# Order of the tensor-engine steps within a tile of the layer-1 linear-attention stage (output projection, query transpose, running sums)

A Trainium2 kernel in raw Bass, reviewed for correctness before it was run.

## The reference

~~~python
import numpy as np
import jax
import jax.numpy as jnp
def _softmax(x, axis=-1):
    return jax.nn.softmax(x, axis=axis)
def _gelu(x):
    return jax.nn.gelu(x, approximate=True)
def _silu(x):
    return jax.nn.silu(x)
def _sigmoid(x):
    return jax.nn.sigmoid(x)
def _layernorm(x, axis=-1, eps=1e-05):
    m = jnp.mean(x, axis=axis, keepdims=True)
    v = jnp.var(x, axis=axis, keepdims=True)
    return (x - m) / jnp.sqrt(v + eps)
def _scatter_add(tgt, idx, src, axis=0):
    return tgt.at[idx].add(src)
def _segment_sum(src, seg, n):
    return jax.ops.segment_sum(src, seg, n)
kernel_name = 'mk_seq_preln_d2_jaxref_r8_b7c2e4'
def setup_inputs(seed: int=0):
    np.random.seed(seed)
    _w = jnp.asarray
    def _L0_attn_setup():
        import jax, jax.numpy as jnp
        import numpy as np
        B, T = (4, 256)
        D_MODEL = 128
        N_HEADS = 8
        HEAD_DIM = 32
        KV_LRANK = 64
        def _orthogonalize_per_head(w):
            chunks = w.reshape(N_HEADS, HEAD_DIM, D_MODEL)
            def ns(m):
                A = m @ m.T
                Bm = 1.5 * jnp.eye(HEAD_DIM, dtype=m.dtype) - 0.5 * A
                return Bm @ m
            return jax.vmap(ns)(chunks).reshape(w.shape)
        key = jax.random.key(seed)
        ks = jax.random.split(key, 6)
        def lin(k, out_dim, in_dim):
            bound = 1.0 / np.sqrt(in_dim)
            return jax.random.uniform(k, (out_dim, in_dim), jnp.float32, -bound, bound)
        Wq = _orthogonalize_per_head(lin(ks[0], N_HEADS * HEAD_DIM, D_MODEL))
        return {'x': jax.random.normal(ks[1], (B, T, D_MODEL), jnp.float32), 'Wq': Wq, 'Wkv_down': lin(ks[2], KV_LRANK, D_MODEL), 'Wk_up': lin(ks[3], N_HEADS * HEAD_DIM, KV_LRANK), 'Wv_up': lin(ks[4], N_HEADS * HEAD_DIM, KV_LRANK), 'Wo': lin(ks[5], D_MODEL, N_HEADS * HEAD_DIM)}
    _L0_attn_in = _L0_attn_setup()
    def _L0_ffn_setup():
        import jax, jax.numpy as jnp
        import numpy as np
        B, S, D, E, F = (2, 128, 128, 14, 256)
        key = jax.random.key(seed)
        k0, k1, k2, k3 = jax.random.split(key, 4)
        h = jax.random.normal(k0, (B, S, D), jnp.float32)
        gate_w = jax.random.normal(k1, (E, D), jnp.float32) * 0.02
        w1 = jax.random.normal(k2, (E, D, F), jnp.float32) * (1.0 / np.sqrt(D).astype(np.float32))
        b1 = jnp.zeros((E, F), jnp.float32)
        w2 = jax.random.normal(k3, (E, F, D), jnp.float32) * (1.0 / np.sqrt(F).astype(np.float32))
        b2 = jnp.zeros((E, D), jnp.float32)
        return {'h': h, 'gate_w': gate_w, 'w1': w1, 'b1': b1, 'w2': w2, 'b2': b2}
    _L0_ffn_in = _L0_ffn_setup()
    def _L1_attn_setup():
        import jax, jax.numpy as jnp
        import numpy as np
        D_MODEL = 128
        N_HEADS = 16
        HEAD_DIM = D_MODEL // N_HEADS
        EPS = 1e-06
        def _feature_map(t):
            return jax.nn.relu(t) + EPS
        key = jax.random.key(seed)
        ks = jax.random.split(key, 5)
        b, s = (2, 256)
        x = jax.random.normal(ks[0], (b, s, D_MODEL), dtype=jnp.float32)
        scale = 1.0 / np.sqrt(D_MODEL)
        Wq = jax.random.normal(ks[1], (D_MODEL, D_MODEL), dtype=jnp.float32) * scale
        Wk = jax.random.normal(ks[2], (D_MODEL, D_MODEL), dtype=jnp.float32) * scale
        Wv = jax.random.normal(ks[3], (D_MODEL, D_MODEL), dtype=jnp.float32) * scale
        Wo = jax.random.normal(ks[4], (D_MODEL, D_MODEL), dtype=jnp.float32) * scale
        return {'x': x, 'Wq': Wq, 'Wk': Wk, 'Wv': Wv, 'Wo': Wo}
    _L1_attn_in = _L1_attn_setup()
    def _L1_ffn_setup():
        import math
        import jax, jax.numpy as jnp
        import numpy as np
        D_MODEL = 128
        D_FF = 512
        N_EXPERTS = 8
        CAPACITY_FACTOR = 1.25
        L, B = (64, 8)
        def _route(tokens, router_w):
            T = tokens.shape[0]
            E = router_w.shape[0]
            capacity = int(math.ceil(T / E * CAPACITY_FACTOR))
            logits = tokens @ router_w.T
            probs = jax.nn.softmax(logits, axis=-1)
            top1_idx = jnp.argmax(probs, axis=-1)
            top1_prob = jnp.max(probs, axis=-1)
            order = jnp.lexsort((-top1_prob, top1_idx))
            sorted_e = top1_idx[order]
            counts = jnp.bincount(top1_idx, length=E)
            start = jnp.cumsum(counts) - counts
            pos_in_group = jnp.arange(T) - start[sorted_e]
            keep_sorted = pos_in_group < capacity
            keep = jnp.zeros((T,), bool).at[order].set(keep_sorted)
            return jnp.where(keep, top1_idx, 0).astype(jnp.int32)
        key = jax.random.key(seed)
        ks = jax.random.split(key, 6)
        s_in = 1.0 / math.sqrt(D_MODEL)
        s_ff = 1.0 / math.sqrt(D_FF)
        return {'x': jax.random.normal(ks[0], (L, B, D_MODEL), dtype=jnp.float32), 'router_w': jax.random.uniform(ks[1], (N_EXPERTS, D_MODEL), minval=-s_in, maxval=s_in), 'W1': jax.random.uniform(ks[2], (N_EXPERTS, D_MODEL, D_FF), minval=-s_in, maxval=s_in), 'b1': jax.random.uniform(ks[3], (N_EXPERTS, D_FF), minval=-s_in, maxval=s_in), 'W2': jax.random.uniform(ks[4], (N_EXPERTS, D_FF, D_MODEL), minval=-s_ff, maxval=s_ff), 'b2': jax.random.uniform(ks[5], (N_EXPERTS, D_MODEL), minval=-s_ff, maxval=s_ff)}
    _L1_ffn_in = _L1_ffn_setup()
    _d = {'L0_attn_x': _L0_attn_in['x'], 'L0_attn_Wq': _L0_attn_in['Wq'], 'L0_attn_Wkv_down': _L0_attn_in['Wkv_down'], 'L0_attn_Wk_up': _L0_attn_in['Wk_up'], 'L0_attn_Wv_up': _L0_attn_in['Wv_up'], 'L0_attn_Wo': _L0_attn_in['Wo'], 'L0_ffn_gate_w': _L0_ffn_in['gate_w'], 'L0_ffn_w1': _L0_ffn_in['w1'], 'L0_ffn_b1': _L0_ffn_in['b1'], 'L0_ffn_w2': _L0_ffn_in['w2'], 'L0_ffn_b2': _L0_ffn_in['b2'], 'L1_attn_Wq': _L1_attn_in['Wq'], 'L1_attn_Wk': _L1_attn_in['Wk'], 'L1_attn_Wv': _L1_attn_in['Wv'], 'L1_attn_Wo': _L1_attn_in['Wo'], 'L1_ffn_router_w': _L1_ffn_in['router_w'], 'L1_ffn_W1': _L1_ffn_in['W1'], 'L1_ffn_b1': _L1_ffn_in['b1'], 'L1_ffn_W2': _L1_ffn_in['W2'], 'L1_ffn_b2': _L1_ffn_in['b2']}
    _x0 = _d['L0_attn_x']
    _d['L0_attn_x'] = jax.random.normal(jax.random.fold_in(jax.random.key(seed), 1), (8, 1024, 128), dtype=_x0.dtype)
    del _x0
    return _d
def reference(L0_attn_x, L0_attn_Wq, L0_attn_Wkv_down, L0_attn_Wk_up, L0_attn_Wv_up, L0_attn_Wo, L0_ffn_gate_w, L0_ffn_w1, L0_ffn_b1, L0_ffn_w2, L0_ffn_b2, L1_attn_Wq, L1_attn_Wk, L1_attn_Wv, L1_attn_Wo, L1_ffn_router_w, L1_ffn_W1, L1_ffn_b1, L1_ffn_W2, L1_ffn_b2):
    def _L0_attn_ref(x, Wq, Wkv_down, Wk_up, Wv_up, Wo):
        import jax, jax.numpy as jnp
        import numpy as np
        B, T = (4, 256)
        D_MODEL = 128
        N_HEADS = 8
        HEAD_DIM = 32
        KV_LRANK = 64
        def _orthogonalize_per_head(w):
            chunks = w.reshape(N_HEADS, HEAD_DIM, D_MODEL)
            def ns(m):
                A = m @ m.T
                Bm = 1.5 * jnp.eye(HEAD_DIM, dtype=m.dtype) - 0.5 * A
                return Bm @ m
            return jax.vmap(ns)(chunks).reshape(w.shape)
        b, t, _ = x.shape
        q = (x @ Wq.T).reshape(b, t, N_HEADS, HEAD_DIM)
        kv_latent = x @ Wkv_down.T
        k = (kv_latent @ Wk_up.T).reshape(b, t, N_HEADS, HEAD_DIM)
        v = (kv_latent @ Wv_up.T).reshape(b, t, N_HEADS, HEAD_DIM)
        scale = HEAD_DIM ** (-0.5)
        scores = jnp.einsum('bqhd,bkhd->bhqk', q, k) * scale
        attn = jax.nn.softmax(scores, axis=-1)
        out = jnp.einsum('bhqk,bkhd->bqhd', attn, v)
        out = out.reshape(b, t, N_HEADS * HEAD_DIM)
        return out @ Wo.T
    def _L0_ffn_ref(h, gate_w, w1, b1, w2, b2):
        import jax, jax.numpy as jnp
        import numpy as np
        B, S, D, E, F = (2, 128, 128, 14, 256)
        Bb, Ss, Dd = h.shape
        x = h.reshape(Bb * Ss, Dd)
        logits = x @ gate_w.T
        probs = jax.nn.softmax(logits, axis=-1)
        top2_p, top2_i = jax.lax.top_k(probs, 2)
        w = top2_p / jnp.maximum(top2_p.sum(-1, keepdims=True), 1e-10)
        hh = jnp.einsum('nd,edf->nef', x, w1) + b1
        hh = jax.nn.gelu(hh, approximate=False)
        all_out = jnp.einsum('nef,efd->ned', hh, w2) + b2
        n = jnp.arange(x.shape[0])
        out0 = all_out[n, top2_i[:, 0]]
        out1 = all_out[n, top2_i[:, 1]]
        moe_out = w[:, 0:1] * out0 + w[:, 1:2] * out1
        result = jnp.clip(x + moe_out, -100.0, 100.0).reshape(Bb, Ss, Dd)
        return result
    def _L1_attn_ref(x, Wq, Wk, Wv, Wo):
        import jax, jax.numpy as jnp
        import numpy as np
        D_MODEL = 128
        N_HEADS = 16
        HEAD_DIM = D_MODEL // N_HEADS
        EPS = 1e-06
        def _feature_map(t):
            return jax.nn.relu(t) + EPS
        b, s, _ = x.shape
        q = (x @ Wq.T).reshape(b, s, N_HEADS, HEAD_DIM)
        k = (x @ Wk.T).reshape(b, s, N_HEADS, HEAD_DIM)
        v = (x @ Wv.T).reshape(b, s, N_HEADS, HEAD_DIM)
        q = _feature_map(q).transpose(0, 2, 1, 3)
        k = _feature_map(k).transpose(0, 2, 1, 3)
        v = v.transpose(0, 2, 1, 3)
        kv = jnp.einsum('bhsd,bhsm->bhsdm', k, v)
        kv_cum = jnp.cumsum(kv, axis=2)
        out = jnp.einsum('bhsd,bhsdm->bhsm', q, kv_cum)
        k_cum = jnp.cumsum(k, axis=2)
        z = 1.0 / (jnp.einsum('bhsd,bhsd->bhs', q, k_cum) + EPS)
        out = out * z[..., None]
        out = out.transpose(0, 2, 1, 3).reshape(b, s, D_MODEL)
        return out @ Wo.T
    def _L1_ffn_ref(x, router_w, W1, b1, W2, b2):
        import math
        import jax, jax.numpy as jnp
        import numpy as np
        D_MODEL = 128
        D_FF = 512
        N_EXPERTS = 8
        CAPACITY_FACTOR = 1.25
        L, B = (64, 8)
        def _route(tokens, router_w):
            T = tokens.shape[0]
            E = router_w.shape[0]
            capacity = int(math.ceil(T / E * CAPACITY_FACTOR))
            logits = tokens @ router_w.T
            probs = jax.nn.softmax(logits, axis=-1)
            top1_idx = jnp.argmax(probs, axis=-1)
            top1_prob = jnp.max(probs, axis=-1)
            order = jnp.lexsort((-top1_prob, top1_idx))
            sorted_e = top1_idx[order]
            counts = jnp.bincount(top1_idx, length=E)
            start = jnp.cumsum(counts) - counts
            pos_in_group = jnp.arange(T) - start[sorted_e]
            keep_sorted = pos_in_group < capacity
            keep = jnp.zeros((T,), bool).at[order].set(keep_sorted)
            return jnp.where(keep, top1_idx, 0).astype(jnp.int32)
        Lx, Bx, D = x.shape
        T = Lx * Bx
        E = router_w.shape[0]
        tokens = x.reshape(T, D)
        final_e = _route(tokens, router_w)
        out = jnp.zeros_like(tokens)
        for e in range(E):
            h = jax.nn.relu(tokens @ W1[e] + b1[e])
            y = h @ W2[e] + b2[e]
            out = out + jnp.where((final_e == e)[:, None], y, 0.0)
        return out.reshape(Lx, Bx, D)
    x = L0_attn_x
    x = x + _L0_attn_ref(_layernorm(x, axis=-1), L0_attn_Wq, L0_attn_Wkv_down, L0_attn_Wk_up, L0_attn_Wv_up, L0_attn_Wo)
    x = x + _L0_ffn_ref(_layernorm(x, axis=-1), L0_ffn_gate_w, L0_ffn_w1, L0_ffn_b1, L0_ffn_w2, L0_ffn_b2)
    x = x + _L1_attn_ref(_layernorm(x, axis=-1), L1_attn_Wq, L1_attn_Wk, L1_attn_Wv, L1_attn_Wo)
    x = x + _L1_ffn_ref(_layernorm(x, axis=-1), L1_ffn_router_w, L1_ffn_W1, L1_ffn_b1, L1_ffn_W2, L1_ffn_b2)
    return x
_drawn_inputs = setup_inputs
def setup_inputs(seed=0):
    import zlib
    import numpy as np
    out = dict(_drawn_inputs(seed))
    spreads = {'L0_ffn_b1': (0.0, 0.1), 'L0_ffn_b2': (0.0, 0.1)}
    factors = {'L1_ffn_b1': 5.535, 'L1_ffn_b2': 4.466}
    for name, (base, spread) in spreads.items():
        noise = np.random.default_rng([zlib.crc32(name.encode()), seed]).standard_normal(out[name].shape)
        drawn = base * np.exp(spread * noise) if base else spread * noise
        out[name] = jnp.asarray(drawn.astype(out[name].dtype))
    for name, factor in factors.items():
        out[name] = (out[name] * factor).astype(out[name].dtype)
    return out
~~~

## The kernel before

This version passed the check below.

Parts that the change does not touch are left out, as marked.

~~~python
from contextlib import ExitStack
import concourse.bass as bass
from concourse import mybir
F32 = mybir.dt.float32
BF16 = mybir.dt.bfloat16
F16 = mybir.dt.float16
I32 = mybir.dt.int32
U32 = mybir.dt.uint32
ALU = mybir.AluOpType
ACT = mybir.ActivationFunctionType
AX = mybir.AxisListType
P = 128
B, T, D = 8, 1024, 128
NTOK = B * T
TILES = NTOK // P
G = 4
GT = G * P
GROUPS = TILES // G
H0, DH0, LR = 8, 32, 64
HW0 = H0 * DH0
UNITS = B * H0
KT = T // P
HALF = 512
SCALE = float(DH0) ** -0.5
F16_BOUND = 2.0 ** 12
MAX_UNIT = 2.0 ** 14
# ... lines 27 to 30 left out
BT = 256
REGION = NTOK + BT
LN_EPS = 1e-5
FEAT_EPS = 1e-6
# ... lines 35 to 46 left out
def semaphores(ctx, nc, prefix, odd):
# ... lines 48 to 50 left out
    def sem(name):
        held.append(nc.alloc_semaphore(f"{prefix}_{name}", num=next(ids)))
# ... lines 53 to 76 left out
def project(nc, c, X, x_in, w, q2, k2, v0, ESCALE):
    with ExitStack() as ctx:
        def sb(name, shape, dt=F32):
            return ctx.enter_context(nc.sbuf_tensor(name, shape, dt))
# ... lines 81 to 92 left out
        p_xT = ctx.enter_context(nc.psum_tensor("pj_pxT", [P, GT], F32))
        p_lat = ctx.enter_context(nc.psum_tensor("pj_plat", [P, GT], F32))
        p_qk = ctx.enter_context(nc.psum_tensor("pj_pqk", [P, 4, GT], F32))
        p_v = ctx.enter_context(nc.psum_tensor("pj_pv", [P, G, HW0], F32))
# ... lines 97 to 311 left out
SLOTS = 4
TURN = 5
SCORES = 2 * KT
RING = SCORES + 1
SCORE_BANKS = tuple(i % 3 for i in range(SLOTS * SCORES - 4)) + (0, 1, 0, 2)
MAX_BANKS = tuple(i % 3 for i in range(SLOTS * RING))
def last_use(banks, i):
    return next(d for d in range(1, len(banks)) if banks[i - d] == banks[i])
POOL_SUMS = (1, 2, 3, 4, 5)
def attend(nc, c, q2, k2, v0, o0, inv0, W0, w, ESCALE):
    with ExitStack() as ctx:
        def sb(name, shape, dt=F32):
            return ctx.enter_context(nc.sbuf_tensor(name, shape, dt))
        sem = semaphores(ctx, nc, "at", True)
        KA, KB = 3 * DH0, 3 * DH0 + 2
        Q = T // 4
# ... lines 328 to 338 left out
        p_s = [ctx.enter_context(nc.psum_tensor(f"p_s{i}", [P, HALF], F32)) for i in range(3)]
        p_m = [ctx.enter_context(nc.psum_tensor(f"p_m{i}", [P, HALF], F32)) for i in range(3)]
        p_o = [ctx.enter_context(nc.psum_tensor(f"p_o{i}", [P, 2, Q], F32)) for i in range(2)]
# ... lines 342 to 352 left out
        LOADS, LAST = 5, UNITS // SLOTS - 1
# ... lines 354 to 400 left out
        def _(sp):
# ... lines 402 to 407 left out
            W = row_width(F0)
# ... lines 409 to 653 left out
def block_table(nc, dve, c, count, experts, blocks, tabs, done, n0):
# ... lines 655 to 659 left out
    R = NTOK // BT
# ... lines 661 to 702 left out
TAIL_STEPS = 2
def tables(ctx, nc, name, choices, experts):
# ... lines 705 to 708 left out
    tabs = {n: ctx.enter_context(nc.sbuf_tensor(f"{name}_{n}", [P, w], F32)) for n, w in wide.items()}
    tabs["over"] = ctx.enter_context(nc.sbuf_tensor(f"{name}_over", [P, slots, experts - 1], F32))
    for n, w in (("row", blocks), ("expert", blocks), ("tail", experts)):
        tabs[n] = ctx.enter_context(nc.sbuf_tensor(f"{name}_{n}", [P, w], I32))
# ... lines 713 to 721 left out
def route2(nc, c, X, XN, GATE, SLOT, tabs, w, o0, xs):
    with ExitStack() as ctx:
        def sb(name, shape, dt=F32):
            return ctx.enter_context(nc.sbuf_tensor(f"r2_{name}", shape, dt))
        sem = semaphores(ctx, nc, "r2", False)
        def ps(name, shape):
            return ctx.enter_context(nc.psum_tensor(f"r2_{name}", shape, F32))
        R = 4
# ... lines 730 to 999 left out
def experts(nc, c, name, odd, E, F, act_fn, tabs, blocks, surplus, weights, xs, ys, named):
    with ExitStack() as ctx:
        def sb(n, shape, dt=F32):
            return ctx.enter_context(nc.sbuf_tensor(f"{name}_{n}", shape, dt))
        sem = semaphores(ctx, nc, name, odd)
        def ps(n, shape):
            return ctx.enter_context(nc.psum_tensor(f"{name}_{n}", shape, F32))
        AHEAD = 4
        NF, NT = F // P, BT // P
        W = row_width(F)
# ... lines 1010 to 1165 left out
def linear(nc, c, X, XN, GATE, SLOT, BESTP, HOT, W1, w, ys):
    with ExitStack() as ctx:
        def sb(name, shape, dt=F32):
            return ctx.enter_context(nc.sbuf_tensor(f"ln_{name}", shape, dt))
        sem = semaphores(ctx, nc, "ln", False)
        def ps(name, shape):
            return ctx.enter_context(nc.psum_tensor(f"ln_{name}", shape, F32))
# ... lines 1173 to 1194 left out
        S = {n: sem(n) for n in (
            "w_in", "ones", "mask", "x_a", "x_c", "stats_a", "stats_c", "root_a", "root_c",
            "rstd_a", "rstd_c", "xn_a", "xn_c", "pxT_a", "pxT_c", "xT_a", "xT_c", "qkv", "qk", "v", "pqT", "qT",
            "kc", "kv", "st", "raw", "state", "cum", "prev", "prod", "o", "poT", "oT", "y", "kept", "logits", "shift",
            "exp", "passed", "w1_in", "moe", "clip", "den", "num", "sum", "eps", "slots", "gated", "top", "router")}
        rows_in = [sem(f"rows_in{i}") for i in range(2)]
        passed = S["passed"]
        block = ctx.enter_context(nc.Block())
        def after(g, n=1):
            return g[0] + (g[1] + n) // 2, (g[1] + n) % 2
        def number(g):
            return g[0] * 2 + g[1]
        def exists(g):
            return not isinstance(number(g), int) or 0 <= number(g) < GROUPS
        def from_first(eng, name, value):
            if not (isinstance(value, int) and value <= 0):
                eng.wait_ge(S[name], value)
        def next_tile(g, t, n=1):
            return after(g, (t + n) // G), (t + n) % G
        def tile_number(g, t):
            return number(g) * G + t
        def prevs(b, tb):
            return b * (KT - 1) + (tb if tb >= 0 else tb + 1)
        def groups(eng, iteration):
            for g in range(-2, 2):
                iteration((g // 2, g % 2))
            with eng.Fori(0, B - 2) as r:
                for i in range(2):
                    iteration((r + 1, i))
            for g in range(GROUPS - 2, GROUPS + 2):
                iteration((g // 2, g % 2))
        def group_of(T_, g, width=D):
            return T_[:, bass.ds(number(g) * G * width, G * width)].rearrange("p (t d) -> p t d", t=G)
        @block.sync
        def _(sp):
            for dst, src in ((wqkv, w["WqkvT"]), (wo, w["Wo1T"]), (wr, w["routerT"])):
                sp.dma_start(dst[:, :], src).then_inc(S["w_in"], 16)
            W = row_width(F1)
            for e in range(E1):
                sp.dma_start(W1[:, e, 0:W], w["weights1"][e]).then_inc(S["w1_in"], 16)
            sp.dma_start(W1[:, :, W:W + D], w["B2"].unsqueeze(0).broadcast_to([P, E1, D])).then_inc(S["w1_in"], 16)
            sp.wait_ge(S["w_in"], 48)
            sp.wait_ge(S["w1_in"], (E1 + 1) * 16)
        @block.gpsimd
        def _(pool):
            def masked(out, keys, reps):
                nc.gpsimd.memset(out, 1.0).then_inc(S["mask"], 1)
                pool.wait_ge(S["mask"], keys + 1)
                nc.gpsimd.affine_select(out=out, in_=out, compare_op=ALU.is_ge, fill=0.0, base=0,
                                        pattern=[[-DH1, H1], [0, reps]], channel_multiplier=1).then_inc(S["mask"], 1)
                pool.wait_ge(S["mask"], keys + 2)
                nc.gpsimd.affine_select(out=out, in_=out, compare_op=ALU.is_ge, fill=0.0, base=DH1 - 1,
                                        pattern=[[DH1, H1], [0, reps]], channel_multiplier=-1).then_inc(S["mask"], 1)
            masked(own_head[:, 0:D].rearrange("p (h m) -> p h m", h=H1), 0, DH1)
            masked(own_head[:, D:D + H1].rearrange("p (h m) -> p h m", h=H1), 3, 1)
            for i in range(2):
                nc.gpsimd.memset(v1[i][:, D:D + 1], 1.0).then_inc(S["ones"], 1)
            def take_slots(g):
                n, i = number(g), g[1]
                nc.gpsimd.tensor_copy(slot[i][:, :], SLOT[:, bass.ds(n * G * 2, G * 2)]).then_inc(S["slots"], 1)
                apart(pool, S["slots"], n + 1, passed)
                if not (isinstance(n, int) and n < 2):
                    apart(pool, S["moe"], n - 1, passed)
            def gather(g, t):
                i = g[1]
                for n in ((0, 1, 2), (3, 4, 5), (6, 7), ())[t]:
                    pool.indirect_dma_start(rows[i][:, n, :], None, ys[:, :],
                                            bass.IndirectOffsetOnAxis(ap=slot[i][:, n:n + 1], axis=0)).then_inc(rows_in[i], 16)
            def gate(g):
                b, i = g
                n = number(g)
                two = rows[i][:, :, :].rearrange("p (t k) d -> p t k d", k=2)
                apart(pool, rows_in[i], (b + 1) * G * 2 * 16, passed)
                nc.gpsimd.tensor_tensor(rows[i][:, :, :], rows[i][:, :, :],
                                        GATE[:, bass.ds(number(g) * G * 2, G * 2)].unsqueeze(2).broadcast_to([P, G * 2, D]),
                                        ALU.mult).then_inc(S["gated"], 1)
                pool.wait_ge(S["gated"], 2 * n + 1)
                nc.gpsimd.tensor_tensor(two[:, :, 0, :], two[:, :, 0, :], two[:, :, 1, :], ALU.add).then_inc(S["gated"], 1)
                if not (isinstance(n, int) and n == 0):
                    apart(pool, S["x_a"], n, passed)
                apart(pool, S["gated"], 2 * n + 2, passed)
                nc.gpsimd.tensor_tensor(moe[:, :, :], two[:, :, 0, :], group_of(XN, g), ALU.add).then_inc(S["moe"], 1)
            def keep_state(g, t):
                n = tile_number(g, t)
                apart(pool, S["raw"], n + 1, passed)
                if not (isinstance(n, int) and n == 0):
                    apart(pool, S["prev"], prevs(g[0], g[1] * G + t), passed)
                nc.gpsimd.tensor_tensor(state[:, 0:D], raw[:, 0:D], own_head[:, 0:D], ALU.mult).then_inc(S["state"], 1)
                nc.gpsimd.tensor_tensor(state[:, D:D + H1], own_head[:, D:D + H1], raw[:, D:D + 1].broadcast_to([P, H1]), ALU.mult).then_inc(S["state"], 1)
            def outer(g, t):
                n = tile_number(g, t)
                pool.wait_ge(S["v"], n + 1)
                from_first(pool, "cum", n - 1)
                shape = [P, H1, DH1, DH1]
                k = qk[t % 2][:, D:2 * D].rearrange("p (h d) -> p h d", h=H1)
                v = v1[t % 2][:, 0:D].rearrange("p (h m) -> p h m", h=H1)
                nc.gpsimd.tensor_tensor(kv[t % 2][:, 0:KV1].rearrange("p (h m d) -> p h m d", h=H1, m=DH1),
                                        k.unsqueeze(2).broadcast_to(shape), v.unsqueeze(3).broadcast_to(shape),
                                        ALU.mult).then_inc(S["kv"], 1)
            def iteration(g):
                for t in range(G):
                    nxt = next_tile(g, t)
                    if exists(g):
                        keep_state(g, t)
                    if exists(nxt[0]):
                        outer(*nxt)
                    if exists(after(g, 2)):
                        if t == 0:
                            take_slots(after(g, 2))
                        gather(after(g, 2), t)
                        if t == 3:
                            gate(after(g, 2))
            pool.wait_ge(S["mask"], 6)
            pool.sem_inc(passed, 1)
            groups(pool, iteration)
        @block.tensor
        def _(pe):
            def turned(src, done):
                for t in range(G):
                    mm = nc.tensor.transpose(p_T[:, t * P:(t + 1) * P], src[:, t, :], c["ident"][:, :])
                mm.then_inc(done, 1)
            def project_tile(g, t):
                n = tile_number(g, t)
                if t == 0:
                    pe.wait_ge(S["xT_a"], number(g) + 1)
                from_first(pe, "v", n)
                nc.tensor.matmul(p_qkv[:, 0:3 * D], xT["a"][:, t * P:(t + 1) * P], wqkv[:, :], start=True,
                                 stop=True).then_inc(S["qkv"], 1)
            def add_state(g, t):
                n, tb = tile_number(g, t), g[1] * G + t
                pe.wait_ge(S["v"], n + 1)
                from_first(pe, "raw", n)
                nc.tensor.matmul(p_st[:, 0:D + 1], qk[t % 2][:, D:2 * D], v1[t % 2][:, :], start=(tb == 0),
                                 stop=(tb == KT - 1), skip_group_check=True).then_inc(S["st"], 1)
            def turn_q(g, t):
                n = tile_number(g, t)
                from_first(pe, "qT", n)
                nc.tensor.transpose(p_T[:, 0:P], qk[t % 2][:, 0:D], c["ident"][:, :]).then_inc(S["pqT"], 1)
            def sums(g, t):
                n = tile_number(g, t)
                pe.wait_ge(S["kv"], n + 1)
                pe.wait_ge(S["kc"], n + 1)
                from_first(pe, "prod", 2 * n)
                for a in range(3):
                    z = min(512, KV1 + D - a * 512)
                    mm = nc.tensor.matmul(p_cum[:, a, 0:z], c["tri"][:, :], kv[t % 2][:, a * 512:a * 512 + z],
                                          start=True, stop=True)
                mm.then_inc(S["cum"], 1)
            def earlier(g, t):
                n = tile_number(g, t)
                if g[1] * G + t == 0:
                    return
                pe.wait_ge(S["qT"], n + 1)
                pe.wait_ge(S["state"], 2 * n)
                pe.wait_ge(S["o"], n)
                nc.tensor.matmul(p_prev[:, 0:D + H1], qT[t % 2][:, :], state[:, :], start=True,
                                 stop=True).then_inc(S["prev"], 1)
            def turn_output(g):
                n = number(g)
                pe.wait_ge(S["o"], n * G + G)
                pe.wait_ge(S["qT"], min(n * G + G + 1, NTOK // P) if isinstance(n, int) else n * G + G + 1)
                turned(o, S["poT"])
            def output_rows(g):
                n = number(g)
                pe.wait_ge(S["oT"], n + 1)
                from_first(pe, "shift", n)
                for t in range(G):
                    mm = nc.tensor.matmul(p_y[:, t, :], oT[:, t * P:(t + 1) * P], wo[:, :], start=True, stop=True)
                mm.then_inc(S["y"], 1)
            def turn_first(g):
                n = number(g)
                from_first(pe, "qT", n * G - 1)
                pe.wait_ge(S["xn_a"], n + 1)
                turned(xn["a"], S["pxT_a"])
            def turn_second(g):
                n = number(g)
                tiles = (n + 2) * G
                pe.wait_ge(S["qT"], min(tiles, NTOK // P) if isinstance(n, int) else tiles)
                pe.wait_ge(S["xn_c"], n + 1)
                turned(xn["c"], S["pxT_c"])
            def router(g):
                n = number(g)
                pe.wait_ge(S["xT_c"], n + 1)
                for t in range(G):
                    mm = nc.tensor.matmul(p_y[:, 0, t * E1:(t + 1) * E1], xT["c"][:, t * P:(t + 1) * P], wr[:, :], start=True, stop=True)
                mm.then_inc(S["logits"], 1)
            def iteration(g):
                before = after(g, -1)
                for t in range(G):
                    nxt, second = next_tile(g, t), next_tile(g, t, 2)
                    if t == 0 and exists(before):
                        turn_output(before)
                    if t == 2 and exists(after(g)):
                        turn_first(after(g))
                    if t == 3 and exists(before):
                        turn_second(before)
                    if exists(nxt[0]):
                        add_state(*nxt)
                    if exists(second[0]):
                        project_tile(*second)
                    if t == 0 and exists(before):
                        output_rows(before)
                    if t == 3 and exists(before):
                        router(before)
                    if exists(nxt[0]):
                        turn_q(*nxt)
                        sums(*nxt)
                        earlier(*nxt)
            pe.wait_ge(S["w_in"], 48)
            pe.wait_ge(S["ones"], 2)
            groups(pe, iteration)
        @block.scalar
        def _(act):
            def root(g, k):
                n = number(g)
                act.wait_ge(S[f"stats_{k}"], 2 * n + 2)
                nc.scalar.activation(rstd[k][:, :], mv[k][:, :, 1], ACT.Sqrt, bias=eps[:, 0:1]).then_inc(S[f"root_{k}"], 1)
            def keep_turned(g, k):
                n = number(g)
                act.wait_ge(S[f"pxT_{k}"], n + 1)
                from_first(act, *(("qkv", n * G) if k == "a" else ("logits", n)))
                nc.scalar.copy(xT[k][:, :], p_T[:, :]).then_inc(S[f"xT_{k}"], 1)
            def keep_rows(g):
                nc.scalar.copy(group_of(XN, g), xn["c"][:, :, :]).then_inc(S["kept"], 1)
            def keep_output(g):
                n = number(g)
                act.wait_ge(S["poT"], n + 1)
                from_first(act, "y", n)
                nc.scalar.copy(oT[:, :], p_T[:, :]).then_inc(S["oT"], 1)
            def keep_sums(g, t):
                n = tile_number(g, t)
                act.wait_ge(S["st"], n + 1)
                from_first(act, "state", 2 * n)
                nc.scalar.copy(raw[:, :], p_st[:, 0:D + 1]).then_inc(S["raw"], 1)
            def keep_values(g, t):
                n = tile_number(g, t)
                act.wait_ge(S["qk"], n + 1)
                from_first(act, "cum", n - 1)
                nc.scalar.copy(v1[t % 2][:, 0:D], p_qkv[:, 2 * D:3 * D]).then_inc(S["v"], 1)
                nc.scalar.copy(kv[t % 2][:, KV1:KV1 + D], qk[t % 2][:, D:2 * D]).then_inc(S["kc"], 1)
            def keep_queries(g, t):
                n, tb = tile_number(g, t), g[1] * G + t
                act.wait_ge(S["pqT"], n + 1)
                from_first(act, "prev", prevs(g[0], tb - 2))
                nc.scalar.copy(qT[t % 2][:, :], p_T[:, 0:P]).then_inc(S["qT"], 1)
            def exps(g):
                act.wait_ge(S["shift"], number(g) + 1)
                nc.scalar.activation(prob[:, :, :], shifted[:, :, :], ACT.Exp).then_inc(S["exp"], 1)
            def normalise(g, k):
                n = number(g)
                apart(act, S[f"rstd_{k}"], 2 * n + 2, passed)
                if not (isinstance(n, int) and n == 0):
                    apart(act, S[f"pxT_{k}"], n, passed)
                    if k == "c":
                        apart(act, S["kept"], n, passed)
                for t in range(G):
                    last = nc.scalar.activation(xn[k][:, t, :], group_of(X, g)[:, t, :], ACT.Identity,
                                                bias=shift[k][:, t:t + 1], scale=rstd[k][:, t:t + 1])
                last.then_inc(S[f"xn_{k}"], 1)
            def iteration(g):
                before = after(g, -1)
                for t in range(G):
                    if exists(g):
                        keep_sums(g, t)
                    if exists(next_tile(g, t)[0]):
                        keep_values(*next_tile(g, t))
                    if t == 0 and exists(after(g, -2)):
                        exps(after(g, -2))
                    if t == 0 and exists(before):
                        keep_output(before)
                    if t == 1 and exists(after(g)):
                        root(after(g), "a")
                    if t == 2 and exists(after(g)):
                        keep_turned(after(g), "a")
                    if t == 2 and exists(before):
                        root(before, "c")
                    if t == 3 and exists(before):
                        keep_turned(before, "c")
                        keep_rows(before)
                    if exists(next_tile(g, t)[0]):
                        keep_queries(*next_tile(g, t))
                    if t == 1 and exists(after(g)):
                        normalise(after(g), "a")
                    if t == 2 and exists(before):
                        normalise(before, "c")
            act.wait_ge(S["eps"], 1)
            groups(act, iteration)
        @block.vector
        def _(dve):
            def clip(g):
                dve.wait_ge(S["moe"], number(g) + 1)
                nc.vector.tensor_scalar(moe[:, :, :], moe[:, :, :], 100.0, -100.0, ALU.min, ALU.max).then_inc(S["clip"], 1)
            def add_moe(g):
                apart(dve, S["clip"], number(g) + 1, passed)
                nc.vector.tensor_tensor(group_of(X, g), group_of(X, g), moe[:, :, :], ALU.add).then_inc(S["x_a"], 1)
            def statistics(g, k):
                apart(dve, S[f"x_{k}"], number(g) + 1, passed)
                for t in range(G):
                    last = nc.vector.bn_stats(stats[k][:, t, :], group_of(X, g)[:, t, :])
                last.then_inc(S[f"stats_{k}"], 1)
            def moments(g, k):
                apart(dve, S[f"stats_{k}"], 2 * number(g) + 1, passed)
                for t in range(G):
                    last = nc.vector.bn_aggr(mv[k][:, t, :], stats[k][:, t, :])
                last.then_inc(S[f"stats_{k}"], 1)
            def scales(g, k):
                n = number(g)
                dve.wait_ge(S[f"root_{k}"], n + 1)
                nc.vector.reciprocal(rstd[k][:, :], rstd[k][:, :]).then_inc(S[f"rstd_{k}"], 1)
                dve.wait_ge(S[f"rstd_{k}"], 2 * n + 1)
                from_first(dve, f"xn_{k}", n)
                nc.vector.scalar_tensor_tensor(out=shift[k][:, :], in0=mv[k][:, :, 0], scalar=-1.0, in1=rstd[k][:, :],
                                               op0=ALU.mult, op1=ALU.mult).then_inc(S[f"rstd_{k}"], 1)
            def features(g, t):
                n, s = tile_number(g, t), t % 2
                dve.wait_ge(S["qkv"], n + 1)
                from_first(dve, "cum", n - 1)
                nc.vector.tensor_scalar(qk[s][:, :], p_qkv[:, 0:2 * D], 0.0, FEAT_EPS, ALU.max, ALU.add).then_inc(S["qk"], 1)
            def attend_tile(g, t):
                n, tb, s = tile_number(g, t), g[1] * G + t, t % 2
                q = qk[s][:, 0:D].rearrange("p (h d) -> p h d", h=H1)
                dve.wait_ge(S["cum"], n + 1)
                from_first(dve, "o", n)
                nc.vector.tensor_tensor(prod[:, KV1:KV1 + D], p_cum[:, 2, 0:D], qk[s][:, 0:D], ALU.mult).then_inc(S["prod"], 1)
                for a in range(2):
                    hs = slice(a * H1 // 2, (a + 1) * H1 // 2)
                    last = nc.vector.tensor_tensor(prod[:, a * 512:(a + 1) * 512].rearrange("p (h m d) -> p h m d", d=DH1, m=DH1),
                                                   p_cum[:, a, :].rearrange("p (h m d) -> p h m d", d=DH1, m=DH1),
                                                   q[:, hs, :].unsqueeze(2).broadcast_to([P, H1 // 2, DH1, DH1]), ALU.mult)
                last.then_inc(S["prod"], 1)
                dve.wait_ge(S["prod"], 2 * n + 1)
                nc.vector.tensor_reduce(den[:, :], prod[:, KV1:KV1 + D].rearrange("p (h d) -> p h d", h=H1), AX.X, ALU.add).then_inc(S["den"], 1)
                dve.wait_ge(S["prod"], 2 * n + 2)
                nc.vector.tensor_reduce(num[:, :].rearrange("p (h m) -> p h m", h=H1),
                                        prod[:, 0:KV1].rearrange("p (h m d) -> p h m d", h=H1, d=DH1), AX.X, ALU.add).then_inc(S["num"], 1)
                dve.wait_ge(S["den"], 3 * n + 1)
                if tb > 0:
                    dve.wait_ge(S["prev"], prevs(g[0], tb))
                    nc.vector.scalar_tensor_tensor(out=den[:, :], in0=den[:, :], scalar=FEAT_EPS,
                                                   in1=p_prev[:, D:D + H1], op0=ALU.add, op1=ALU.add).then_inc(S["den"], 1)
                    dve.wait_ge(S["num"], n + 1)
                    nc.vector.tensor_tensor(p_prev[:, 0:D], num[:, :], p_prev[:, 0:D], ALU.add).then_inc(S["sum"], 1)
                else:
                    nc.vector.tensor_scalar(den[:, :], den[:, :], FEAT_EPS, None, ALU.add).then_inc(S["den"], 1)
                dve.wait_ge(S["den"], 3 * n + 2)
                nc.vector.reciprocal(den[:, :], den[:, :]).then_inc(S["den"], 1)
                dve.wait_ge(S["den"], 3 * n + 3)
                if t == 0:
                    from_first(dve, "poT", number(g))
                if tb > 0:
                    dve.wait_ge(S["sum"], prevs(g[0], tb))
                total_num = p_prev[:, 0:D] if tb > 0 else num[:, :]
                nc.vector.tensor_tensor(o[:, t, :].rearrange("p (h m) -> p h m", h=H1), total_num.rearrange("p (h m) -> p h m", h=H1),
                                        den[:, :].unsqueeze(2).broadcast_to([P, H1, DH1]), ALU.mult).then_inc(S["o"], 1)
            def add_output(g):
                dve.wait_ge(S["y"], number(g) + 1)
                nc.vector.tensor_tensor(group_of(X, g), group_of(X, g), p_y[:, :, :], ALU.add).then_inc(S["x_c"], 1)
            wide = [P, G, E1]
            def shift_logits(g):
                n = number(g)
                logits = p_y[:, 0, 0:G * E1].rearrange("p (t e) -> p t e", e=E1)
                dve.wait_ge(S["logits"], n + 1)
                nc.vector.tensor_reduce(top[:, :], logits, AX.X, ALU.max).then_inc(S["top"], 1)
                dve.wait_ge(S["top"], n + 1)
                nc.vector.tensor_tensor(shifted[:, :, :], logits, top[:, :].unsqueeze(2).broadcast_to(wide), ALU.subtract).then_inc(S["shift"], 1)
            def choose(g, step):
                n = number(g)
                if step == 0:
                    dve.wait_ge(S["exp"], n + 1)
                    nc.vector.tensor_reduce(total[:, :], prob[:, :, :], AX.X, ALU.add).then_inc(S["router"], 1)
                elif step == 1:
                    nc.vector.scalar_tensor_tensor(out=rank[:, :, :], in0=shifted[:, :, :], scalar=0.0,
                                                   in1=order[:, :].unsqueeze(1).broadcast_to(wide),
                                                   op0=ALU.is_ge, op1=ALU.mult).then_inc(S["router"], 1)
                elif step == 2:
                    dve.wait_ge(S["router"], ROUTER * n + 1)
                    nc.vector.reciprocal(BESTP[:, bass.ds(n * G, G)], total[:, :]).then_inc(S["router"], 1)
                elif step == 3:
                    dve.wait_ge(S["router"], ROUTER * n + 2)
                    nc.vector.tensor_reduce(first[:, :], rank[:, :, :], AX.X, ALU.max).then_inc(S["router"], 1)
                elif step == 5:
                    dve.wait_ge(S["router"], ROUTER * n + 4)
                    nc.vector.tensor_tensor(HOT[:, :, bass.ds(n * G, G)].rearrange("p e t -> p t e"),
                                            order[:, :].unsqueeze(1).broadcast_to(wide),
                                            first[:, :].unsqueeze(2).broadcast_to(wide), ALU.is_equal).then_inc(S["router"], 1)
            ROUTER = 5
            def iteration(g):
                before, coming, choosing = after(g, -1), after(g), after(g, -2)
                for t in range(G):
                    if exists(g):
                        attend_tile(g, t)
                    if exists(next_tile(g, t, 2)[0]):
                        features(*next_tile(g, t, 2))
                    if t == 0:
                        for first, step in ((clip, 0), (add_moe, 1), (None, 2), (statistics, 3), (moments, 4), (None, 5)):
                            if first and exists(coming):
                                first(coming, *(("a",) if first in (statistics, moments) else ()))
                            if exists(choosing):
                                choose(choosing, step)
                    if t == 1:
                        if exists(before):
                            add_output(before)
                        if exists(coming):
                            scales(coming, "a")
                        if exists(before):
                            statistics(before, "c")
                            moments(before, "c")
                    if t == 2 and exists(before):
                        scales(before, "c")
# ... lines 1604 to 1609 left out
BITS = 27
def capacity(nc, c, X, XN, BESTP, HOT, tabs, xs):
    with ExitStack() as ctx:
        def sb(name, shape, dt=F32):
            return ctx.enter_context(nc.sbuf_tensor(f"cp_{name}", shape, dt))
        sem = semaphores(ctx, nc, "cp", True)
        ET = [P, E1, TILES]
# ... lines 1617 to 1619 left out
        SPLIT = P // E1
        PER = NTOK // SPLIT
# ... lines 1622 to 1626 left out
        R = 4
# ... lines 1628 to 1630 left out
        p_count = ctx.enter_context(nc.psum_tensor("cp_p_count", [P, 512], F32))
        p_turned = ctx.enter_context(nc.psum_tensor("cp_p_turned", [P, E1 // 2, P], F32))
        p_rank = ctx.enter_context(nc.psum_tensor("cp_p_rank", [P, E1, TILES], F32))
        p_tiles = ctx.enter_context(nc.psum_tensor("cp_p_tiles", [P, E1, TILES], F32))
# ... lines 1635 to 1779 left out
def program(nc, a, out, upto=99):
    with ExitStack() as ctx:
        def sb(n, shape, dt=F32):
            return ctx.enter_context(nc.sbuf_tensor(n, shape, dt))
        def dram(n, shape, dt=F32):
            return nc.dram_tensor(n, shape, dt, kind="Internal").ap()
        c = {n: sb(f"c_{n}", [P, P]) for n in ("ident", "tri", "stri", "ones", "iota")}
        X = sb("X", [P, TILES * D])
        WALL = sb("WALL", [P, max(E0 * (row_width(F0) + D), E1 * (row_width(F1) + D))])
        W0 = WALL[:, 0:E0 * (row_width(F0) + D)].rearrange("p (e w) -> p e w", e=E0)
        W1 = WALL[:, 0:E1 * (row_width(F1) + D)].rearrange("p (e w) -> p e w", e=E1)
        GATE, SLOT = sb("GATE", [P, TILES * 2]), sb("SLOT", [P, TILES * 2], I32)
        q2, k2 = dram("q2", [2, UNITS, DH0, T], F16), dram("k2", [2, UNITS, DH0, T], F16)
        ESCALE = sb("ESCALE", [P, 1])
# ... lines 1794 to 1798 left out
        BESTP, HOT = sb("BESTP", [P, TILES]), sb("HOT", [P, E1, TILES])
# ... lines 1800 to 1805 left out
        XN = sb("XN", [P, TILES * D])
# ... lines 1807 to 1816 left out
def layout(d):
    import numpy as np
    t = lambda a: np.ascontiguousarray(np.swapaxes(a, -1, -2))
    def expert_rows(w1, b1, w2):
        E = w1.shape[0]
# ... lines 1822 to 1830 left out
def kernel(**inputs):
# ... lines 1832 to 1836 left out
    a = {k: nc.dram_tensor(f"in_{k}", v.shape, mybir.dt.from_np(v.dtype), kind="ExternalInput").ap()
         for k, v in arrays.items()}
    out = nc.dram_tensor("out_0", (B, T, D), F32, kind="ExternalOutput").ap()
# ... lines 1840 to 1843 left out
~~~

## The change

In the `linear` stage, the tensor engine handles one tile per step and also fits in group-level work: transposing the attention output, projecting it through `wo`, and the router. The change moves the output projection `output_rows(before)` from ahead of the current tile's query transpose and running sums to behind them. The next tile's `turn_q`, `sums` and `earlier` then no longer queue behind the wait for ScalarE's copy of the turned output. The vector engine should get `p_cum` and `p_prev` sooner, while `p_y` is still filled before its reader at `t == 1`.

~~~diff
--- before.py
+++ after.py
@@ -1391,16 +1391,16 @@
                     if exists(nxt[0]):
                         add_state(*nxt)
                     if exists(second[0]):
                         project_tile(*second)
-                    if t == 0 and exists(before):
-                        output_rows(before)
                     if t == 3 and exists(before):
                         router(before)
                     if exists(nxt[0]):
                         turn_q(*nxt)
                         sums(*nxt)
                         earlier(*nxt)
+                    if t == 0 and exists(before):
+                        output_rows(before)
             pe.wait_ge(S["w_in"], 48)
             pe.wait_ge(S["ones"], 2)
             groups(pe, iteration)
         @block.scalar
~~~

## The check

The check is the build for the chip, then a run in the instruction-level simulator with its race detector on. The run must end, and the outputs must be finite and agree with the reference within bounds. The ways it can end:

A. it passes
B. a data race: two accesses to the same memory (SBUF, PSUM or DRAM) that nothing orders, a PSUM bank conflict among them
C. a semaphore race: a wait that different increments can meet, or an increment or clear that is not ordered with a wait and can change what the wait sees
D. deadlock or hang: instructions wait on each other for ever, whether the build finds the cycle, the simulator stops, or the run times out
E. NaN or inf turns up in an output or on the way
F. wrong values: finite, but they differ from the reference by more than the check allows
G. a read of memory that was never written or still holds another tile's data, or an access out of bounds
H. the build refuses the kernel: no space, an operand or instruction that the hardware rules do not allow, or a check of the builder such as low-precision accumulation
I. the chip stops the program with an error

## The review, before the run

The change only reorders PE's instruction stream at `t == 0`. What can break is any ordering that the moved `output_rows` supplied to the steps it used to precede.

**p_T (least trusted).** Four producers share this PSUM tensor: `turn_output`, `turn_first`, `turn_second` (all four 128-column blocks) and `turn_q` (`p_T[:, 0:P]`). ScalarE reads it in `keep_output`, `keep_turned` and `keep_queries`. A full turn followed by `turn_q` needs a PE wait on ScalarE's copy in between.
- At `t == 2`, `turn_first` is followed by `project_tile(second)` with its `t` equal to 0. That waits for `xT_a`, so this case is safe.
- At `t == 3`, `turn_second` is followed by `router(before)`, which waits for `xT_c`. This case is safe too.
- At `t == 0`, `turn_output` was followed by `output_rows`, whose `pe.wait_ge(S["oT"], n + 1)` covered `keep_output`. That wait now comes after `turn_q`.

**Whether another wait covers `t == 0`.** Take g = 1 in the static prologue, with before = group 0 and nxt = tile 5.
- `turn_output` waits for o >= 4 and qT >= 5, then writes all of `p_T` and raises poT to 1.
- `add_state` of tile 5 waits for v >= 6 and raw >= 5. ScalarE raises these in `keep_values` of tile 5 and `keep_sums` of tile 4. Both stand ahead of `keep_output(before)` in its iteration.
- `project_tile` of tile 6 waits only for v >= 6, because its `xT_a` wait is for `t == 0` alone.
- `turn_q` of tile 5 waits for qT >= 5. That is the copy of tile 4, made in the previous iteration at `t == 3`. `turn_output` already waited for the same value.

None of these increments follows `nc.scalar.copy(oT[:, :], p_T[:, :])` in ScalarE's stream. The only wait on `oT` in this stage is in `output_rows`. So PE's transpose into `p_T[:, 0:P]` and ScalarE's read of `p_T` are unordered. They touch the same bytes and the same bank. The Trainium skill's PSUM page says a TensorE write and a ScalarE read of one bank and quadrant at the same time is a collision, and that the hardware does not arbitrate.

If PE wins, `oT[:, 0:128]` receives tile 5's queries in place of tile 0's output. The pattern repeats for every group with a following group, in the Fori body too. Only g = GROUPS escapes, because nxt does not exist there.

**Deadlock.** `sums` needs kv and kc of tile 5; Pool's `outer` and ScalarE's `keep_values` supply them without needing y. `earlier` needs qT >= 6: ScalarE runs `keep_output` (poT is already up; y >= 0 is skipped for group 0) and then `keep_queries`, since pqT is raised. DVE reaches `add_output` only after `attend_tile` of tile 5, which needs cum and prev. Both are now issued before y, so there is no cycle.

**p_y.** `output_rows` still waits for `shift` >= n and still precedes `router` at `t == 3`. `add_output` waits for y, and logits follow `xT_c`. Safe.

**oT in SBUF.** `keep_output` waits for y >= n before overwriting it, and `output_rows` waits for oT. Safe.

**p_st, p_cum, p_prev, p_qkv.** Their waits (`raw`, `prod`, `o`, `v`) are inside their own helpers and unchanged.

**Semaphore counts.** Each helper runs as often as before and each semaphore that is waited on keeps its one incrementing engine. y still rises once per group, and pqT and qT once per tile. No new ambiguity.

**Shapes, dtypes, space, uninitialised reads.** Nothing here is touched by the move.

**Numerics.** The arithmetic is unchanged. Wrong values could come only through the overwritten `p_T`, and the race detector should stop the run on that access pair before outputs are compared.

Chances: A 4%, B 88%, C 2%, D 2%, E 0%, F 3%, G 1%, H 0%, I 0%.
Forecast: B.

## The result

The version failed with a data race.

~~~text
PsumBankConflict: PSUM bank conflict (core 0): Activation READ(ln_p_T) and the earlier PE WRITE(ln_p_T) both use PSUM bank 0, partitions 0-31, and nothing orders them: the earlier instruction is PE instruction #6101 and engine Activation is only synchronized with PE instructions through #6098. Two engines may not access one 2048-byte PSUM bank within the same 32-partition quadrant at the same time, reads included and whether or not their bytes overlap (here partitions 0-127 on PE and 0-127 on Activation): the bank is one single-ported RAM per partition and the hardware does not arbitrate. On trn2 the NEFF runs to completion and NRT reports TRAINIUM_NC_ERROR_TYPE_PSUM_COLLISION (NRT_EXEC_COMPLETED_WITH_ERR, code 1004), a colliding read can return corrupted data and a colliding Activation or DVE write is mostly dropped; measured for every pairing of a PE write, an Activation read or write and a DVE read or write in one block, clean across quadrants and across banks. Order the two with a semaphore wait, or put them on different banks. (neuron-cc's scheduler fences such pairs, in a pass concourse does not run; Tile serializes the accesses to each PSUM bank.)
Prior Instruction I-8353 :  PE Matmult wait:S[ln_qT]>=5 out=[dt.float32@ln_p_T_set:[[512, 128], [1, 128]]] in=[dt.float32@c_ident_set:[[128, 128], [1, 128]], dt.float32@ln_qk1_set:[[256, 128], [1, 128]]] start_tensor_calc=True stop_tensor_calc=True is_transpose=True tile_size=(128, 128) tile_position=(0, 0)  update:S[ln_pqT]++1
Current Instruction I-8979 : ACT TensorCopy wait:S[ln_poT]>=1 out=[dt.float32@ln_oT_set:[[512, 128], [1, 512]]] in=[dt.float32@ln_p_T_set:[[512, 128], [1, 512]]]  update:S[ln_oT]++1
~~~

## The repair

A later version passed the same check. Against the failing version:

~~~diff
--- before.py
+++ after.py
@@ -1288,22 +1288,22 @@
                 shape = [P, H1, DH1, DH1]
                 k = qk[t % 2][:, D:2 * D].rearrange("p (h d) -> p h d", h=H1)
                 v = v1[t % 2][:, 0:D].rearrange("p (h m) -> p h m", h=H1)
                 nc.gpsimd.tensor_tensor(kv[t % 2][:, 0:KV1].rearrange("p (h m d) -> p h m d", h=H1, m=DH1),
                                         k.unsqueeze(2).broadcast_to(shape), v.unsqueeze(3).broadcast_to(shape),
                                         ALU.mult).then_inc(S["kv"], 1)
             def iteration(g):
                 for t in range(G):
                     nxt = next_tile(g, t)
+                    if exists(nxt[0]):
+                        outer(*nxt)
                     if exists(g):
                         keep_state(g, t)
-                    if exists(nxt[0]):
-                        outer(*nxt)
                     if exists(after(g, 2)):
                         if t == 0:
                             take_slots(after(g, 2))
                         gather(after(g, 2), t)
                         if t == 3:
                             gate(after(g, 2))
             pool.wait_ge(S["mask"], 6)
             pool.sem_inc(passed, 1)
             groups(pool, iteration)
@@ -1386,26 +1386,26 @@
                         turn_output(before)
                     if t == 2 and exists(after(g)):
                         turn_first(after(g))
                     if t == 3 and exists(before):
                         turn_second(before)
                     if exists(nxt[0]):
                         add_state(*nxt)
                     if exists(second[0]):
                         project_tile(*second)
+                    if t == 0 and exists(before):
+                        output_rows(before)
                     if t == 3 and exists(before):
                         router(before)
                     if exists(nxt[0]):
                         turn_q(*nxt)
                         sums(*nxt)
                         earlier(*nxt)
-                    if t == 0 and exists(before):
-                        output_rows(before)
             pe.wait_ge(S["w_in"], 48)
             pe.wait_ge(S["ones"], 2)
             groups(pe, iteration)
         @block.scalar
         def _(act):
             def root(g, k):
                 n = number(g)
                 act.wait_ge(S[f"stats_{k}"], 2 * n + 2)
                 nc.scalar.activation(rstd[k][:, :], mv[k][:, :, 1], ACT.Sqrt, bias=eps[:, 0:1]).then_inc(S[f"root_{k}"], 1)
~~~

## Which parts matter

Each of these was run through the same check:

- only the part of the repair at lines 1297 to 1300 (from `if exists(g):`) of the failing version: failed with a data race, as before
- only the part of the repair at lines 1395 to 1395 (from `if t == 3 and exists(before):`) of the failing version: failed with a data race ("PsumBankConflict: PSUM bank conflict (core 0): PE WRITE(ln_p_y) and the earlier DVE READ(ln_p_y) both use PSUM bank 7, partitions 0-31, and nothing orders them: the earlier instruction is DVE instruction #3476 and engine PE is only synchronized with DVE instructions through #3470. Two engines may not access one 2048-byte PSUM bank within the same 32-partition quadrant at the same time, reads included and whether or not their bytes overlap (here partitions 0-127 on DVE and 0-127 on PE): the bank is one single-ported RAM per partition and the hardware does")
- only the part of the repair at lines 1401 to 1402 (from `if t == 0 and exists(before):`) of the failing version: failed with a data race, as before
- the repair without its part at lines 1297 to 1300 (from `if exists(g):`) of the failing version: passed the check
- the repair without its part at lines 1395 to 1395 (from `if t == 3 and exists(before):`) of the failing version: failed with a data race, as before
- the repair without its part at lines 1401 to 1402 (from `if t == 0 and exists(before):`) of the failing version: failed with a data race ("PsumBankConflict: PSUM bank conflict (core 0): PE WRITE(ln_p_y) and the earlier DVE READ(ln_p_y) both use PSUM bank 7, partitions 0-31, and nothing orders them: the earlier instruction is DVE instruction #3476 and engine PE is only synchronized with DVE instructions through #3470. Two engines may not access one 2048-byte PSUM bank within the same 32-partition quadrant at the same time, reads included and whether or not their bytes overlap (here partitions 0-127 on DVE and 0-127 on PE): the bank is one single-ported RAM per partition and the hardware does")

## Why

**The fault.** PSUM tensor `p_T` is shared. `turn_output(before)` fills all four 128-column blocks, and ScalarE copies the whole tensor with `nc.scalar.copy(oT[:, :], p_T[:, :])`. `turn_q` then reuses the first block: `nc.tensor.transpose(p_T[:, 0:P], ...)`. In the passing version `output_rows(before)` stood between the two on PE, and its `pe.wait_ge(S["oT"], n + 1)` held PE until the copy had finished. That wait looks like protection for the `wo` matmuls, but it also protected `p_T`. The change moves it behind `turn_q`.

**The order of events.** Take group g = 1, t = 0, so before is group 0 and nxt is tile 5.

- PE: `turn_output(group 0)` raises `poT` to 1. `add_state` of tile 5 waits for v >= 6 and raw >= 5. `project_tile` of tile 6 waits for v >= 6. `turn_q` of tile 5 waits for qT >= 5, a value `turn_output` had already waited for.
- ScalarE: `keep_sums` of tile 4 raises raw to 5 and `keep_values` of tile 5 raises v to 6. Only after them comes `keep_output(group 0)`, waiting for poT >= 1.

Every increment PE waits for between the turn and the overwrite therefore precedes the copy in ScalarE's stream, so PE may write `p_T[:, 0:P]` before, during or after the copy.

The tool names exactly this pair. The prior instruction is a PE transpose with `wait:S[ln_qT]>=5`, input `ln_qk1` (5 % 2 = 1) and update `S[ln_pqT]`. The current one is the ScalarE copy with `wait:S[ln_poT]>=1` into `ln_oT`. ScalarE is synchronized through PE #6098 and the conflicting write is #6101. That gap fits `add_state`, `project_tile` and `turn_q` at one matmul each, if #6098 is the last transpose of `turn_output` and waits are not numbered; the numbering rule is not shown.

**What removes it.** The repair moves `output_rows(before)` back to just after `project_tile`. This needs both the insertion and the deletion of the later call.

- Insertion alone, or the repair without the deletion, fails with a conflict on `p_y`. `output_rows` then runs twice per group. Both calls ask for the same `shift` value (for group 0 none), and `y` rises twice. `add_output` of group n waits for y >= n + 1, which for group 0 the first of the two increments meets, and for later groups the surplus from earlier groups already meets. So its wait no longer puts its read of `p_y` after the last write by that group's `output_rows`. That reading fits the message, but which group's read it caught is not shown.
- Deletion alone, or the repair without the insertion, fails as before, since no `oT` wait then precedes `turn_q`. `y` would also never rise, so `add_output` could not proceed; the race stops the run first.
- The Pool swap of `outer` and `keep_state` has nothing to do with it. Alone it fails as before, and the repair without it passes.

The move is a cure. In PE program order the `oT` wait again precedes the overwrite, so the copy must be complete before `turn_q` writes.

**Not settled.** Keeping `output_rows` late and placing a separate `oT` wait for `before` ahead of `turn_q` at `t == 0` would supply the same order; not run. The outputs of the failing version were never compared, and no timing of either order is shown.

## On a chip

Yes, it can do harm. The Trainium skill's PSUM page states that a TensorE write and a ScalarE read of one bank and quadrant at once are not arbitrated, end in status 1004 and mostly return wrong data; the tool message gives the same status and says that the read can return corrupted data. By the code, even without a simultaneous access, a transpose that lands before the copy puts tile 5's queries where tile 0's output should be in `oT`; how often either would happen is not shown.

## The review in hindsight

The review was right in both letter and cause. The deciding step was listing the four producers of `p_T` and asking, for each full turn followed by `turn_q`, which PE wait stands for ScalarE's copy. It closed `t == 2` with `xT_a` and `t == 3` with `xT_c`, then found that at `t == 0` the wait "now comes after `turn_q`".

It then checked whether any other wait implied the copy. With numbers for tile 5 it showed that v >= 6, raw >= 5 and qT >= 5 are all raised ahead of `keep_output(before)` in ScalarE's stream. The tool's pair carries the same values, qT >= 5 against poT >= 1.

It also saw that the race report would come before any comparison of values, which separated B from F. No real flaw shows against the runs. Its findings that the change adds no cycle were not tested, since the run stopped at the race.

## What to carry to other kernels

When a step is moved within one engine's stream, list the waits inside it and ask which later instructions relied on them, including for buffers the step itself never touches. Here the wait on `oT` also guarded the reuse of `p_T`. For a PSUM tensor shared by several producers, check each overwrite for a wait that follows the previous reader's completion. A wait on the same reading engine is not enough if its increment comes earlier in that engine's stream than the read.
